# A change to a kernel

A Trainium2 kernel in raw Bass. Each change is traced through the code before it is run; then its result is given, and at the end why.

## The inputs

From the reference program:

~~~python
kernel_name = 'mk_gnn_ffn_d1_gnn_r32_9c66ad'
~~~

The reference program's inputs, by name, type and shape:

~~~text
x: float32 [3125, 256]
src: int32 [53125]
dst: int32 [53125]
L0_gnn_gcn_W: float32 [256, 256]
L0_gnn_gcn_b: float32 [256]
L0_gnn_lin_W: float32 [256, 256]
L0_gnn_lin_b: float32 [256]
L0_gnn_gate_W: float32 [256, 256]
L0_gnn_gate_b: float32 [256]
L0_gnn_bn_gamma: float32 [256]
L0_gnn_bn_beta: float32 [256]
L0_ffn_Wr: float32 [256, 8]
L0_ffn_br: float32 [8]
L0_ffn_ln_g: float32 [8, 256]
L0_ffn_ln_b: float32 [8, 256]
L0_ffn_W1: float32 [8, 256, 1024]
L0_ffn_b1: float32 [8, 1024]
L0_ffn_W2: float32 [8, 1024, 256]
L0_ffn_b2: float32 [8, 256]
~~~

## The kernel

This version passes the check below. Parts that the changes do not touch are left out, as marked.

~~~python
from contextlib import ExitStack
import concourse.bass as bass
from concourse import mybir
P = 128
F32, F16, I32 = mybir.dt.float32, mybir.dt.float16, mybir.dt.int32
ALU = mybir.AluOpType
ACT = mybir.ActivationFunctionType
AX = mybir.AxisListType.X
EPS = 1e-5
WINDOW = 64
SLOTS = 13
BASES = 8
PART = 10
OH = 6
SLOT_ROWS = 256
U = 2
LOW = 64
XN_SCALE = 1024.0
EXPONENT = 0x7F800000
def build_gnn_moe(nc, x, src, dst, gcn_W, gcn_b, lin_W, lin_b, gate_W, gate_b, bn_gamma, bn_beta,
                  Wr, br, ln_g, ln_b, W1, b1, W2, b2, out):
    N, D = x.shape
    E, _, H = W1.shape
    EDGES = src.shape[0]
    NT = -(-N // P)
    NPAD = NT * P
    KD, KH = D // P, H // P
    LAST = N - (NT - 1) * P
    BODY = 2 * SLOTS
    ET = BODY * 2 * E
    ROWS = ET // 4
    FULL = EDGES // (4 * P)
    TAIL = EDGES - FULL * 4 * P
    XG = (NT - 1) // 4
    CH = 400
    NCH = NPAD // CH
    ST = (2 * N + E * (SLOT_ROWS - 1)) // SLOT_ROWS
    SC = ST * SLOT_ROWS // P
    NB = ST // U
    HIGH = NPAD // LOW
    HIGH_POOL = 18
    DUMP = 2 * NPAD
    EW = E * KD * H
    assert KD == 2 and ET * P >= EDGES and FULL == ROWS - 1 and 0 < TAIL <= 4 * P and ROWS <= P
    assert ST % U == 0 and NPAD % CH == 0 and (LOW + HIGH) * ET <= 4 * EW - 2 * KD * D and NPAD < 2 ** 15
    assert 2 * LOW == P and SLOT_ROWS == 2 * P
    CB1, CG = 0, E * KH
    CB = CG + E * KD
    CV = CB + E * KD
    PROWS = CV + 5 * KD
    t_dram = nc.dram_tensor("message_table", (NPAD, 2 * D), F16, kind="Internal").ap()
    xnT_dram = nc.dram_tensor("xnT_table", (P, KD, NPAD), F32, kind="Internal").ap()
    dinv_dram = nc.dram_tensor("dinv_row", (NT, P), F32, kind="Internal").ap()
    xn_dram = nc.dram_tensor("token_table", (NPAD, 2 * D), F16, kind="Internal").ap()
    y_dram = nc.dram_tensor("expert_rows", (DUMP + SC * P, D), F32, kind="Internal").ap()
    with ExitStack() as ctx:
        def sb(name, shape, dt):
            return ctx.enter_context(nc.sbuf_tensor(name, shape, dt))
        def sem(name):
            return ctx.enter_context(nc.semaphore(name))
        WALL = sb("WALL", [P, 4 * EW], F16)
# ... lines 62 to 68 left out
        A = sb("A", [P, KD * NPAD], F32)
        B = sb("B", [P, KD * NPAD], F32)
        R = sb("R", [P, SLOTS * D], F32)
        S = sb("S", [P, KD * H], F32)
        AT = A[:].rearrange("p (k n) -> p k n", k=KD)
        BT = B[:].rearrange("p (k n) -> p k n", k=KD)
        BR = B[:].rearrange("p (t d) -> p t d", d=D)
        RS = R[:].rearrange("p (s d) -> p s d", d=D)
# ... lines 77 to 91 left out
        XN = [RS[:, 7, :], RS[:, 8, :]]
        XS = [RS[:, i, :] for i in (9, 10, 2, 3)]
        TS = [RS[:, 11, :], RS[:, 12, :]]
        TH = [RS[:, i, :].bitcast(F16) for i in (0, 1, 4, 5)]
# ... lines 96 to 114 left out
        npass_f, npass_i = small[0:1, 0:1], small[0:1, 1:4].bitcast(I32)
        wam, wmax = small[:, 4:5], small[:, 5:6]
        wp2 = small[:, 6:7]
        wsc = small[:, 7:8]
        epst = small[:, 8:9]
        halfb = small[:, 9:11]
        bmv = small[:, 12:16].rearrange("p (k v) -> p k v", k=KD)
        bsq, brs, bsc, bbi = small[:, 16:18], small[:, 18:20], small[:, 20:22], small[:, 22:24]
        iota_p = small[:, 24:25]
        zsc, zinv = small[:, 27:28], small[:, 28:29]
        lnb = small[:, 29:31]
        bnew = small[:, 56:56 + KH]
        wam2 = small[:, 25:26]
        wamr = small[:, 26:27]
        sc1, shs, sc2 = small[:, 32:32 + E], small[:, 40:40 + E], small[:, 48:48 + E]
        svx = A[:, 22 * P:22 * P + 6 * NT].rearrange("p (t v) -> p t v", v=6)
        bsv = R[:, NPAD:NPAD + KD * NCH * 6].rearrange("p (k c v) -> p k c v", k=KD, v=6)
        svh = RS[:, 10, 0:6 * NT].rearrange("p (t v) -> p t v", v=6)
        nst = sb("nst", [P, 8, NT], F32)
        oh = nst[:].rearrange("p a t -> p (a t)")[:, 0:OH * WINDOW // 2].bitcast(F16).rearrange("p (i w) -> p i w", i=OH)
        HN = [RS[:, 0, :], RS[:, 1, :]]
        V = [RS[:, 2, :], RS[:, 3, :]]
        VT = [RS[:, 4, :], RS[:, 5, :]]
        XH = [RS[:, i, :].bitcast(F16) for i in (6, 7, 0, 1)]
        WrS = RS[:, 8, 0:KD * E].rearrange("p (k e) -> p k e", k=KD)
        brS = RS[:, 8, 16:16 + E]
        NE = NT * E
        def rt(i):
            return A[:, i * 256:i * 256 + NE].rearrange("p (t e) -> p t e", e=E)
        tri = A[:, 20 * 256:20 * 256 + P]
        valid = A[:, 21 * 256:21 * 256 + NT]
        far = A[:, 21 * 256 + 32:21 * 256 + 32 + NT]
        iota16 = A[:, 22 * 256:22 * 256 + P // 2].bitcast(F16)
        LO = R[:, 0:NT * P].bitcast(F16).rearrange("p (t n) -> p t n", n=P)
        V2 = A[:, 0:2 * NT * SC].bitcast(F16).rearrange("p (v t n) -> p v t n", v=2, n=SC)
        lt16 = A[:, 22 * 256 + 64:22 * 256 + 64 + 2 * NT].bitcast(F16).rearrange("p (v t) -> p v t", v=2)
        wts = route[:, 0:2 * NT].rearrange("p (k t) -> p k t", k=2)
        gidx = route[:, 2 * NT:2 * NT + SC].bitcast(I32)
        sidx = route[:, 2 * NT + SC:2 * NT + 2 * SC].bitcast(I32)
        exp_i = route[:, 2 * NT + 2 * SC:2 * NT + 2 * SC + ST].bitcast(I32)
        g0 = 2 * NT + 2 * SC + ST
        gi = route[:, g0:g0 + 4].bitcast(I32)
        si = route[:, g0 + 4:g0 + 8].bitcast(I32)
        XT16 = [A[:, 512 * i:512 * (i + 1)].bitcast(F16).rearrange("p (v k t) -> p v k t", v=2, k=KD) for i in range(2)]
        HF = A[:, 1024:3072]
        HHI = A[:, 3072:4096].bitcast(F16)
        HLO = A[:, 4096:5120].bitcast(F16)
        XGr = [RS[:, i, :].bitcast(F16) for i in range(4)]
        Y = [RS[:, 4 + i, :] for i in range(4)]
        FIN = [A[:, 2048 * i:2048 * (i + 1)].rearrange("p (t k d) -> p t k d", t=4, k=2) for i in range(3)]
        def ps(name, shape, dt=F32):
            return ctx.enter_context(nc.psum_tensor(name, shape, dt))
        PH = ps("ph", [P, 2048])
        Q = [PH[:, 512 * i:512 * (i + 1)] for i in range(4)]
        G = [PH[:, 0:1024].rearrange("p (m n) -> p m n", m=KD), PH[:, 1024:2048].rearrange("p (m n) -> p m n", m=KD)]
        PA = [ps("pa0", [P, 512]), ps("pa1", [P, 512])]
        PB = ps("pb", [P, 512])
        P16 = ps("p16", [P, 1024], F16)
        MS = [PA[0], PA[1], Q[1], Q[2]]
        SPANS = ((0, 3), (3, 5), (5, 7), (7, 8))
        def dbc(c0, c1):
            return S[:, KD * D + c0 * CH:KD * D + c1 * CH] if c1 <= 3 else R[:, c0 * CH:c1 * CH]
        s_const0, s_const, s_pads = sem("const0"), sem("const"), sem("pads")
        s_edges, s_xlast, s_par, s_gcnw, s_linw = (sem(n) for n in ("edges", "xlast", "par", "gcnw", "linw"))
        s_x = [sem(f"xin{i}") for i in range(4)]
        s_edge_f, s_tmin, s_edge_T, s_tmin_bc, s_span_T = (
            sem(n) for n in ("edge_f", "tmin", "edge_T", "tmin_bc", "span_T"))
        s_dve = sem("dve_chain")
        s_edges_done, s_masks, s_hist, s_degsq, s_dinv = (
            sem(n) for n in ("edges_done", "masks", "hist", "degsq", "dinv"))
        s_par_T, s_params, s_mean, s_sq = (sem(n) for n in ("par_T", "params", "mean", "sq"))
        s_xn, s_xT, s_xTc, s_xw, s_ts, s_thi, s_tlo, s_tT, s_z0 = (
            sem(n) for n in ("xn", "xT", "xTc", "xw", "ts", "thi", "tlo", "tT", "z0"))
        s_hi_masks = sem("hi_masks")
        s_gmax, s_gmax_pe = sem("gmax"), sem("gmax_pe")
        s_t_st = [sem(f"t_st{i}") for i in range(4)]
        s_xs_st = [sem(f"xs_st{i}") for i in range(4)]
        s_dinv_T, s_dinv_Tc, s_dinv_st = (sem(n) for n in ("dinv_T", "dinv_Tc", "dinv_st"))
        s_slot = [sem(f"slot{i}") for i in range(SLOTS)]
        s_idx, s_hold, s_oh, s_msg, s_zadd, s_passb, s_passgo = (
            sem(n) for n in ("idx", "hold", "oh", "msg", "zadd", "passb", "passgo"))
        s_xnT_ld, s_xl, s_xlc = (sem(n) for n in ("xnT_ld", "xl", "xlc"))
        s_w_ld, s_w_bias, s_w_fold, s_w_am, s_w_amT, s_w_amr, s_w_bc, s_w_sc, s_w_hi, s_w_lo, s_w_sc0, s_w_am0, s_lnb, s_brow, s_browT = (
            sem(n) for n in ("w_ld", "w_bias", "w_fold", "w_am", "w_amT", "w_amr", "w_bc", "w_sc", "w_hi", "w_lo",
                             "w_sc0", "w_am0", "lnb", "brow", "browT"))
        s_gathered, s_gate_ld = sem("gathered"), sem("gate_ld")
        s_dbc = {c0: sem(f"dbc{c0}") for c0, c1 in SPANS}
        s_zs, s_tanh, s_gate, s_sig, s_dx, s_dxg, s_mix, s_h = (
            sem(n) for n in ("zs", "tanh", "gate", "sig", "dx", "dxg", "mix", "h"))
        s_bnsq, s_bn = sem("bnsq"), sem("bn")
        s_hn, s_hT, s_x2 = (sem(n) for n in ("hn", "hT", "x2"))
        s_xpad2, s_wr = sem("xpad2"), sem("wr")
        s_var, s_sq1, s_v2, s_sq2 = (sem(n) for n in ("var", "sq1", "v2", "sq2"))
        s_v, s_vT, s_vTc, s_log, s_xhi, s_xlo = (sem(n) for n in ("v", "vT", "vTc", "log", "xhi", "xlo"))
        s_xh_st = [sem(f"xh_st{i}") for i in range(4)]
        s_tri, s_sh, s_exp, s_msum, s_cnt, s_onehots, s_perm, s_routed = (
            sem(n) for n in ("tri", "sh", "exp", "msum", "cnt", "onehots", "perm", "routed"))
        s_b2 = sem("b2")
        s_xg = [sem(f"xg{i}") for i in range(4)]
        s_sc = [sem(f"sc{i}") for i in range(4)]
        s_gcopy, s_xgT, s_xt, s_h1, s_gelu, s_hs, s_y, s_yr = (
            sem(n) for n in ("gcopy", "xgT", "xt", "h1", "gelu", "hs", "y", "yr"))
        s_yload = [sem(f"yload{i}") for i in range(3)]
        s_fin0, s_fin, s_out = sem("fin0"), sem("fin"), sem("out")
        block = ctx.enter_context(nc.Block())
        ds = bass.ds
        def over_tiles(engine, step):
            for t in range(4):
                step(lambda d: t - d, t)
            with engine.Fori(1, NT // 4) as g:
                for i in range(4):
                    step(lambda d: g * 4 + (i - d), i)
            for t in range(NT // 4 * 4, NT + 3):
                step(lambda d: t - d, t % 4)
        def exists(t):
            return not isinstance(t, int) or 0 <= t < NT
        def since(t, n):
            return not isinstance(t, int) or t >= n
        def ring_full(engine, sems):
            for i in range(4):
                engine.wait_ge(sems[i], 16 * ((NT - i + 3) // 4))
        @block.sync
        def _(sp):
            sp.wait_ge(s_pads, 3)
            for rows, v in ((edge_d, dst), (edge_s, src)):
                sp.dma_start(rows[0:FULL, :], v[0:FULL * 4 * P].rearrange("(r c) -> r c", c=4 * P)).then_inc(s_edges, 16)
                sp.dma_start(rows[FULL:FULL + 1, 0:TAIL],
                             v[FULL * 4 * P:EDGES].rearrange("(r c) -> r c", r=1)).then_inc(s_edges, 16)
            for i in range(4):
                sp.dma_start(BR[:, i * XG:(i + 1) * XG, :],
                             x[i * XG * P:(i + 1) * XG * P, :].rearrange("(t p) d -> p t d", p=P)).then_inc(s_x[i], 16)
            sp.dma_start(BR[0:LAST, NT - 1, :], x[(NT - 1) * P:N, :]).then_inc(s_xlast, 16)
            sp.dma_start(gcnW, gcn_W.rearrange("(k p) n -> p k n", p=P)).then_inc(s_gcnw, 16)
            sp.dma_start(linWv, lin_W.rearrange("(k p) n -> p k n", p=P)).then_inc(s_linw, 16)
            def store_tile(t, i):
                sp.wait_ge(s_xTc, t + 1)
                sp.dma_start(xnT_dram[:, :, ds(t * P, P)], XS[i].rearrange("p (k n) -> p k n", k=KD)).then_inc(s_xs_st[i], 16)
                sp.wait_ge(s_tlo, t + 1)
                sp.dma_start(t_dram[ds(t * P, P), :], TH[i]).then_inc(s_t_st[i], 16)
            with sp.Fori(0, NT // 4) as g:
                for i in range(4):
                    store_tile(g * 4 + i, i)
            store_tile(NT - 1, 0)
            sp.wait_ge(s_dinv_Tc, 1)
            sp.dma_start(dinv_dram[:, :], XN[1][0:NT, 0:P]).then_inc(s_dinv_st, 16)
            ring_full(sp, s_xs_st)
            sp.wait_ge(s_xn, NT)
            sp.dma_start(BT, xnT_dram[:, :, :]).then_inc(s_xnT_ld, 16)
            sp.wait_ge(s_xw, NT)
            with sp.Fori(0, E) as e:
                sp.wait_ge(s_w_lo, e + 1)
                sp.dma_start(SW1, W1[ds(e, 1), :, :].rearrange("a (k p) h -> p (a k) h", p=P)).then_inc(s_w_ld, 16)
# ... lines 267 to 273 left out
            for c0, c1 in SPANS:
                if c0:
                    sp.wait_ge(s_gathered, 1)
                sp.dma_start(dbc(c0, c1), dinv_dram.rearrange("t p -> (t p)")[c0 * CH:c1 * CH]
                             .rearrange("(a n) -> a n", a=1).to_broadcast([P, (c1 - c0) * CH])).then_inc(s_dbc[c0], 16)
            sp.wait_ge(s_h, NCH)
            sp.wait_ge(s_xpad2, 1)
# ... lines 281 to 284 left out
            sp.dma_start(WrS, Wr.rearrange("(k p) e -> p k e", p=P)).then_inc(s_wr, 16)
            sp.dma_start(brS, br.rearrange("(a e) -> a e", a=1).to_broadcast([P, E])).then_inc(s_wr, 16)
            sp.dma_start(S[:], b2.rearrange("(a e) d -> a (e d)", a=1).to_broadcast([P, E * D])).then_inc(s_b2, 16)
            def store_token(t, i):
                sp.wait_ge(s_xlo, t + 1)
                sp.dma_start(xn_dram[ds(t * P, P), :], XH[i]).then_inc(s_xh_st[i], 16)
            with sp.Fori(0, NT // 4) as g:
                for i in range(4):
# ... lines 293 to 296 left out
            def load_y(g, i):
                sp.dma_start(FIN[i], y_dram[ds(g * 8 * P, 8 * P), :].rearrange("(t p k) d -> p t k d", p=P, k=2)
                             ).then_inc(s_yload[i], 16)
            def store_out(g):
                sp.wait_ge(s_fin, g * 4 + 4)
                sp.dma_start(out[ds(g * 4 * P, 4 * P), :].rearrange("(t p) d -> p t d", p=P),
                             BR[:, ds(g * 4, 4), :]).then_inc(s_out, 16)
# ... lines 304 to 314 left out
            sp.wait_ge(s_out, 16 * (NT // 4 + 1))
            ring_full(sp, s_t_st)
        @block.gpsimd
        def _(pool):
# ... lines 319 to 334 left out
            for j in range(HIGH_POOL):
                last = pool.tensor_scalar(mask_hi[:, j, :], hi16, float(j), None, ALU.is_equal)
            last.then_inc(s_hi_masks, 1)
            ring_full(pool, s_t_st)
            pool.wait_ge(s_edges_done, 1)
            pool.wait_ge(s_tT, NT)
            pool.wait_ge(s_dinv_st, 16)
            ring_full(pool, s_xs_st)
            def gather_body(n0, round0):
                for r in range(2):
                    pool.wait_ge(s_idx, round0 + (r + 1))
                    for j in range(SLOTS):
                        pool.wait_ge(s_msg, n0 + (r * SLOTS + j + 1))
                        pool.sem_inc(s_hold, 1)
                        pool.indirect_dma_start(
                            out=RS[:, j, :].bitcast(F16), out_offset=None, in_=t_dram[:, :],
                            in_offset=bass.IndirectOffsetOnAxis(ap=idx_ring[:, r * SLOTS + j:r * SLOTS + j + 1], axis=0),
                        ).then_inc(s_slot[j], 16)
            with pool.Fori(0, 2 * E) as b:
                gather_body(b * BODY, b * 2)
            pool.wait_ge(s_edges_done, 1)
            npass = pool.value_load(npass_i[:, 2:3], min_val=1, max_val=NPAD // WINDOW)
            with pool.If(npass > 1):
                with pool.Fori(1, npass) as w:
                    with pool.Fori(0, 2 * E) as b:
                        gather_body(w * ET + b * BODY, w * (4 * E + 1) + b * 2)
            pool.wait_ge(s_xlc, KD * NCH)
            for c in range(NCH):
                z = AT[:, :, c * CH:(c + 1) * CH]
                pool.wait_ge(s_tanh, c + 1)
                pool.wait_ge(s_gate, c + 1)
                pool.tensor_tensor(z, z, BT[:, :, c * CH:(c + 1) * CH], ALU.subtract).then_inc(s_dx, 1)
            pool.wait_ge(s_h, NCH)
            pool.memset(BR[:, NT - 1, :], 0.0).then_inc(s_xpad2, 1)
            pool.wait_ge(s_hn, NT)
            pool.affine_select(out=tri, in_=ones[:], compare_op=ALU.is_gt, fill=0.0, base=0,
                               pattern=[[1, P]], channel_multiplier=-1).then_inc(s_tri, 1)
            pool.affine_select(out=valid, in_=ones[:, 0:NT], compare_op=ALU.is_ge, fill=0.0, base=N - 1,
                               pattern=[[-P, NT]], channel_multiplier=-1).then_inc(s_tri, 1)
            slot_id = A[:, 21 * 256 + 64:21 * 256 + 64 + SC]
            pool.iota(slot_id, pattern=[[P, SC]], base=DUMP, channel_multiplier=1,
                      allow_small_or_imprecise_dtypes=True).then_inc(s_tri, 1)
            pool.iota(iota16, pattern=[[1, P]], base=0, channel_multiplier=0,
                      allow_small_or_imprecise_dtypes=True).then_inc(s_tri, 1)
            pool.wait_ge(s_routed, 1)
            ring_full(pool, s_xh_st)
            def gather_x(n, i, count, first):
                if not first:
                    pool.wait_ge(s_xgT, n - 1)
                pool.tensor_copy(gi[:, 2 * i:2 * i + 2], gidx[:, ds(n * 2, 2)]).then_inc(s_gcopy, 1)
                pool.wait_ge(s_gcopy, count)
                pool.sem_inc(s_hold, 1)
                for h in range(2):
                    j = 2 * i + h
                    pool.indirect_dma_start(out=XGr[j], out_offset=None, in_=xn_dram[:, :],
                                            in_offset=bass.IndirectOffsetOnAxis(ap=gi[:, j:j + 1], axis=0)
                                            ).then_inc(s_xg[j], 16)
            def scatter_y(n, b, i, count, first):
                if not first:
                    for h in range(2):
                        pool.wait_ge(s_sc[2 * i + h], b * 16)
                pool.tensor_copy(si[:, 2 * i:2 * i + 2], sidx[:, ds(n * 2, 2)]).then_inc(s_gcopy, 1)
                pool.wait_ge(s_gcopy, count)
                for h in range(2):
                    j = 2 * i + h
                    pool.wait_ge(s_yr, n * 2 + h + 1)
                    pool.sem_inc(s_hold, 1)
                    pool.indirect_dma_start(out=y_dram[:, :],
                                            out_offset=bass.IndirectOffsetOnAxis(ap=si[:, j:j + 1], axis=0),
                                            in_=Y[j], in_offset=None).then_inc(s_sc[j], 16)
            def turn(b, first, gathers):
                for i in range(U):
                    n = b * U + i
                    if i < gathers:
                        gather_x(n + 3, 1 - i, n * 2 + 4, False)
                        scatter_y(n, b, i, n * 2 + 5, first)
                    else:
                        scatter_y(n, b, i, n + ST + 1, first)
# ... lines 413 to 420 left out
        def _(act):
# ... lines 422 to 480 left out
            for c in range(NCH + 4):
# ... lines 482 to 487 left out
                if 0 <= c - 2 < NCH:
                    act.wait_ge(s_gate, c - 2 + 1)
                    for m in range(KD):
                        g = G[c % 2][:, m, 0:CH]
                        last = act.activation(g, g, ACT.Tanh, bias=halfb[:, m:m + 1], scale=0.5)
                    last.then_inc(s_sig, 1)
                if 0 <= c - 4 < NCH:
# ... lines 495 to 498 left out
            act.activation(bsq, bmv[:, :, 1:2].rearrange("p k a -> p (k a)"), ACT.Sqrt, bias=epst).then_inc(s_bnsq, 1)
            act.wait_ge(s_bn, 1)
            def norm_tile(t, i, first):
                if not first:
                    act.wait_ge(s_hT, t - 1)
                for m in range(KD):
                    last = act.activation(HN[i][:, m * P:(m + 1) * P], AT[:, m, ds(t * P, P)], ACT.Identity,
                                          bias=bbi[:, m:m + 1], scale=bsc[:, m:m + 1])
                last.then_inc(s_hn, 1)
            for i in range(2):
                norm_tile(i, i, True)
            with act.Fori(1, NT // 2) as g:
                for i in range(2):
                    norm_tile(g * 2 + i, i, False)
            norm_tile(NT - 1, 0, False)
            act.wait_ge(s_var, 1)
            act.activation(nst[:, 3, :], nst[:, 2, :], ACT.Sqrt, bias=epst, scale=1.0 / D).then_inc(s_sq1, 1)
            act.wait_ge(s_v2, 1)
            act.activation(nst[:, 5, :], nst[:, 4, :], ACT.Sqrt, bias=epst, scale=1.0 / D).then_inc(s_sq2, 1)
            def token_step(tile, s):
                t, i = tile(0), s % 2
                if exists(t):
                    act.wait_ge(s_v, t + 1)
                    if since(t, 4):
                        act.wait_ge(s_xh_st[s], (t - s) * 4)
                    act.activation(XH[s][:, 0:D], V[i], ACT.Copy).then_inc(s_xhi, 1)
                    act.wait_ge(s_vT, t + 1)
                    if since(t, 2):
                        act.wait_ge(s_log, t - 1)
                    act.activation(VT[i], PA[i][:, 0:D], ACT.Copy).then_inc(s_vTc, 1)
            over_tiles(act, token_step)
            act.wait_ge(s_sh, 1)
            act.activation(rt(1), rt(1), ACT.Exp).then_inc(s_exp, 1)
            act.wait_ge(s_routed, 1)
            def turn(b, first):
                for i in range(U):
                    n = b * U + i
                    e = act.value_load(exp_i[0:1, ds(n, 1)], min_val=0, max_val=E - 1)
                    act.wait_ge(s_xgT, n + 1)
                    if not first:
                        act.wait_ge(s_h1, (n - 1) * 4)
                    act.activation(XT16[i].rearrange("p v k t -> p (v k t)"), P16[:], ACT.Copy).then_inc(s_xt, 1)
                    for c in range(KH):
                        if c % 2 == 0:
                            act.wait_ge(s_h1, n * 4 + (c // 2 + 1))
                        if c % 4 == 0 and not (first and i == 0):
                            act.wait_ge(s_hs, n * 4 + (c // 2 - 2))
                        act.activation(HF[:, c * SLOT_ROWS:(c + 1) * SLOT_ROWS], PH[:, c * SLOT_ROWS:(c + 1) * SLOT_ROWS],
                                       ACT.Gelu, bias=params[:, ds(e * KH + c, 1)],
                                       scale=sc1[:, ds(e, 1)]).then_inc(s_gelu, 1)
            turn(0, True)
            with act.Fori(1, NB) as b:
                turn(b, False)
        @block.tensor
        def _(pe):
            pe.wait_ge(s_const, 6)
            pe.wait_ge(s_edge_f, 2)
            for k, rows in enumerate((edge_df, edge_sf)):
                for c in range(4):
                    last = pe.transpose(Q[k][:, c * ROWS:(c + 1) * ROWS], rows[0:ROWS, c * P:(c + 1) * P],
                                        ident[0:ROWS, 0:ROWS])
                last.then_inc(s_edge_T, 1)
            pe.wait_ge(s_tmin, 5)
            for c in range(4):
                last = pe.matmul(Q[2][:, c * ROWS:(c + 1) * ROWS], tmin_w[0:ROWS, c * P:(c + 1) * P],
                                 ident[0:ROWS, 0:ROWS], start=True, stop=True)
            last.then_inc(s_tmin_bc, 1)
# ... lines 566 to 608 left out
            def sums(n0, round0, step=None):
                for k in range(BODY):
# ... lines 611 to 621 left out
                    last.then_inc(s_msg, 1)
            pe.sem_inc(s_msg, SLOTS)
            pe.wait_ge(s_linw, 16)
            pe.wait_ge(s_xnT_ld, 16)
            pe.wait_ge(s_params, 1)
            def top(u):
                pe.wait_ge(s_w_am, u + 1)
                pe.transpose(PB[0:1, 128:256], wam, ident[:]).then_inc(s_w_amT, 1)
            def spread(u):
                pe.wait_ge(s_w_amr, u + 1)
                pe.matmul(PB[:, 256:257], ones[0:1, :], wamr[0:1, :], start=True, stop=True).then_inc(s_w_bc, 1)
# ... lines 633 to 662 left out
                def step(k):
                    if k == 9:
                        top(e + E)
                    if k == 12:
                        spread(e + E)
# ... lines 668 to 683 left out
            def rows_of(t, i, first):
                pe.wait_ge(s_hn, t + 1)
                if not first:
                    pe.wait_ge(s_x2, t - 1)
                for k in range(KD):
                    last = pe.transpose(PA[i][:, k * P:(k + 1) * P], HN[i][:, k * P:(k + 1) * P], ident[:])
                last.then_inc(s_hT, 1)
            for i in range(2):
                rows_of(i, i, True)
            with pe.Fori(1, NT // 2) as g:
                for i in range(2):
                    rows_of(g * 2 + i, i, False)
            rows_of(NT - 1, 0, False)
            pe.wait_ge(s_wr, 32)
            def token_step(tile, s):
                t, i = tile(0), s % 2
                if exists(t):
                    pe.wait_ge(s_v, t + 1)
                    if since(t, 2):
                        pe.wait_ge(s_vTc, t - 1)
                    for k in range(KD):
                        last = pe.transpose(PA[i][:, k * P:(k + 1) * P], V[i][:, k * P:(k + 1) * P], ident[:])
                    last.then_inc(s_vT, 1)
                t, i = tile(1), (s - 1) % 2
                if exists(t):
                    pe.wait_ge(s_vTc, t + 1)
                    for k in range(KD):
                        last = pe.matmul(PB[:, ds(t * E, E)], VT[i][:, k * P:(k + 1) * P], WrS[:, k, :],
                                         start=(k == 0), stop=(k == KD - 1))
                    last.then_inc(s_log, 1)
            pe.wait_ge(s_x2, NT)
            over_tiles(pe, token_step)
            pe.wait_ge(s_msum, 1)
            pe.wait_ge(s_tri, 4)
            pe.matmul(Q[0][:, 0:NE], tri, rt(6).rearrange("p t e -> p (t e)"), start=True, stop=True)
            pe.matmul(Q[1][:, 0:NE], ones[:], rt(6).rearrange("p t e -> p (t e)"), start=True, stop=True).then_inc(s_cnt, 1)
            for n in range(2 * NT):
                if n % PART == 0:
                    pe.wait_ge(s_onehots, n // PART + 1)
                mm = pe.matmul(Q[2][:, 0:2 * SC].rearrange("p (v t) -> p v t", v=2), LO[:, n, :], V2[:, :, n, :],
                               start=(n == 0), stop=(n == 2 * NT - 1))
            mm.then_inc(s_perm, 1)
            pe.wait_ge(s_routed, 1)
            def tokens_T(n, b, i, first):
                for h in range(2):
                    pe.wait_ge(s_xg[2 * i + h], (b + 1) * 16)
                if not first:
                    pe.wait_ge(s_xt, n)
                for h in range(2):
                    for q in range(4):
                        last = pe.transpose(P16[:, q * SLOT_ROWS + h * P:q * SLOT_ROWS + (h + 1) * P],
                                            XGr[2 * i + h][:, q * P:(q + 1) * P], ident16[:])
                last.then_inc(s_xgT, 1)
            def up(n, e, i, first):
                pe.wait_ge(s_xt, n + 1)
                for c in range(KH):
                    if not first and c % 2 == 0:
                        pe.wait_ge(s_gelu, (n - 1) * KH + (c + 2))
                    q = 0
                    for k in range(KD):
                        for w, v in ((W1hi, 0), (W1hi, 1), (W1lo, 0)):
                            last = pe.matmul(PH[:, c * SLOT_ROWS:(c + 1) * SLOT_ROWS],
                                             w[:, ds(e, 1), k, c * P:(c + 1) * P].rearrange("p a h -> p (a h)"),
                                             XT16[i][:, v, k, :], start=(q == 0), stop=(q == 3 * KD - 1))
                            q += 1
                    if c % 2 == 1:
                        last.then_inc(s_h1, 1)
            def down(n, e, first):
                if not first:
                    pe.wait_ge(s_yr, n * 2)
                for half in range(2):
                    pe.wait_ge(s_hs, n * 4 + 2 * (half + 1))
                    for c in range(half * KH // 2, (half + 1) * KH // 2):
# ... lines 757 to 763 left out
            def expert(n):
                return pe.value_load(exp_i[0:1, ds(n, 1)], min_val=0, max_val=E - 1)
            def turn(b, first, last):
                before = None if first else expert(b * U - 1)
                es = [expert(b * U + i) for i in range(U)]
                for i in range(U):
                    n = b * U + i
                    if not (last and i == U - 1):
                        tokens_T(n + 1, b if i < U - 1 else b + 1, 1 - i, False)
                    up(n, es[i], i, first and i == 0)
                    if i or not first:
                        down(n - 1, es[i - 1] if i else before, first)
# ... lines 776 to 782 left out
        def _(dve):
            made = [0]
            def link(ins):
                made[0] += 1
                ins.then_inc(s_dve, 1)
                dve.wait_ge(s_dve, made[0])
# ... lines 789 to 801 left out
            def tiles_of(v):
                return v.rearrange("p (q c) -> p q c", c=4)
            def rows4(q):
                return q[:, 0:ET].rearrange("p (c q) -> p q c", c=4)
            dve.wait_ge(s_edge_T, 2)
            dve.tensor_copy(tiles_of(src_i[:, 0:ET]), rows4(Q[1]))
# ... lines 808 to 824 left out
            link(dve.tensor_copy(params[:], PB[:, 0:PROWS]))
            dve.tensor_scalar(halfb, params[:, CV + 2 * KD:CV + 3 * KD], 0.5, None, ALU.mult).then_inc(s_params, 1)
            dve.sem_inc(s_edges_done, 1)
            dve.tensor_copy(ident16[:], ident[:])
            def combine(sv):
                m_e, q_e, m_o, q_o = (sv[:, :, v:v + 1].rearrange("p t a -> p (t a)") for v in (1, 2, 4, 5))
                dve.tensor_tensor(nst[:, 0, :], m_e, m_o, ALU.add)
                dve.tensor_tensor(nst[:, 2, :], q_e, q_o, ALU.add)
                link(dve.tensor_tensor(nst[:, 1, :], m_e, m_o, ALU.subtract))
                link(dve.tensor_tensor(nst[:, 1, :], nst[:, 1, :], nst[:, 1, :], ALU.mult))
                dve.tensor_scalar(nst[:, 0, :], nst[:, 0, :], 0.5, None, ALU.mult)
                return dve.scalar_tensor_tensor(out=nst[:, 2, :], in0=nst[:, 1, :], scalar=D / 4.0, in1=nst[:, 2, :],
                                                op0=ALU.mult, op1=ALU.add)
            dve.wait_ge(s_gcnw, 16)
            dve.tensor_reduce(wam, S[:, 0:KD * D], AX, ALU.max, apply_absolute_value=True).then_inc(s_gmax, 1)
            for j in range(LOW):
                dve.tensor_scalar(mask_lo[:, j, :], lo16, float(j), None, ALU.is_equal)
            for j in range(HIGH_POOL, HIGH):
                last = dve.tensor_scalar(mask_hi[:, j, :], hi16, float(j), None, ALU.is_equal)
            last.then_inc(s_masks, 1)
            dve.wait_ge(s_gmax_pe, 1)
# ... lines 846 to 882 left out
            def onehot(n0, c0, k):
                dve.wait_ge(s_msg, n0 + (SLOTS - OH + 1 + k))
                dve.tensor_scalar(oh[:, k % OH, :], iota_w[:], dst_rel[:, ds(c0 + k, 1)], None, ALU.is_equal).then_inc(s_oh, 1)
            def add(n0, base, k):
                dve.wait_ge(s_msg, n0 + (SLOTS + k + 1))
                dve.wait_ge(s_zadd, n0 + (k + 4))
                z = AT[:, :, ds(base, WINDOW)]
                dve.tensor_tensor(z, z, MS[k % 4][:, 0:KD * WINDOW].rearrange("p (m w) -> p m w", m=KD),
                                  ALU.add).then_inc(s_zadd, 1)
            def indices(b, r):
                dve.tensor_copy(idx_ring[:, r * SLOTS:(r + 1) * SLOTS],
                                src_i[:, ds(b * BODY + r * SLOTS, SLOTS)]).then_inc(s_idx, 1)
# ... lines 895 to 912 left out
            def row_max(u):
                dve.wait_ge(s_w_amT, u + 1)
                dve.tensor_reduce(wamr[0:1, :], PB[0:1, 128:256], AX, ALU.max).then_inc(s_w_amr, 1)
            def scale(u):
                dve.wait_ge(s_w_bc, u + 1)
                dve.tensor_scalar(wmax, PB[:, 256:257], 1e-30, None, ALU.max).then_inc(s_w_sc0, 1)
                dve.wait_ge(s_w_sc0, u * 3 + 1)
                dve.tensor_scalar(wp2.bitcast(I32), wmax.bitcast(I32), EXPONENT, None, ALU.bitwise_and).then_inc(s_w_sc0, 1)
                dve.wait_ge(s_w_sc0, u * 3 + 2)
                dve.reciprocal(wmax, wp2).then_inc(s_w_sc0, 1)
                dve.wait_ge(s_w_sc0, u * 3 + 3)
            def low_part(u, dest, hi):
                dve.wait_ge(s_w_hi, u + 1)
                dve.scalar_tensor_tensor(out=dest, in0=S[:], scalar=wsc, in1=hi, op0=ALU.mult,
                                         op1=ALU.subtract).then_inc(s_w_lo, 1)
            indices(0, 0)
            dve.sem_inc(s_zadd, 4)
            dve.wait_ge(s_z0, NT)
            dve.sem_inc(s_w_lo, 1)
            with dve.Fori(0, E) as e:
                bcol = params[:, ds(e * KH, KH)]
# ... lines 934 to 978 left out
            with dve.If(npass > 1):
                with dve.Fori(1, npass) as w:
# ... lines 981 to 985 left out
                    indices(0, 0)
                    dve.sem_inc(s_passgo, 1)
                    with dve.Fori(0, 2 * E) as b:
                        adds(w * ET + b * BODY, b)
            dve.wait_ge(s_zadd, npass * ET + 4)
            dve.sem_inc(s_gathered, 1)
            for c in range(NCH):
                if c in s_dbc:
# ... lines 994 to 1024 left out
            def x2_tile(t, i):
                v = BR[:, ds(t, 1), :].rearrange("p a d -> p (a d)")
                dve.wait_ge(s_hT, t + 1)
                dve.tensor_tensor(v, v, PA[i][:, 0:D], ALU.add).then_inc(s_x2, 1)
                dve.wait_ge(s_x2, t + 1)
                return dve.bn_stats(svh[:, ds(t, 1), :].rearrange("p a v -> p (a v)"), v)
            for q in range(4):
                dve.wait_ge(s_x[q], 32)
# ... lines 1033 to 1046 left out
            def token_step(tile, s):
                t, i = tile(0), s % 2
                if exists(t):
                    if since(t, 2):
                        dve.wait_ge(s_vT, t - 1)
                        dve.wait_ge(s_xlo, t - 1)
                    dve.tensor_scalar(V[i], BR[:, ds(t, 1), :].rearrange("p a d -> p (a d)"), nst[:, 0, ds(t, 1)],
                                      nst[:, 7, ds(t, 1)], ALU.subtract, ALU.mult).then_inc(s_v, 1)
                t, i = tile(1), (s - 1) % 4
                if exists(t):
                    dve.wait_ge(s_xhi, t + 1)
                    dve.tensor_tensor(XH[i][:, D:2 * D], V[i % 2], XH[i][:, 0:D], ALU.subtract).then_inc(s_xlo, 1)
            over_tiles(dve, token_step)
            def bc_e(v):
                return v.rearrange("p (t a) -> p t a", a=1).to_broadcast([P, NT, E])
            def bc_t(v, n=E):
                return v.rearrange("p (a e) -> p a e", a=1).to_broadcast([P, NT, n])
            m1, zs, p1, p2 = nst[:, 1, :], nst[:, 2, :], nst[:, 3, :], nst[:, 4, :]
            i1, i2, pos = nst[:, 6, :], nst[:, 7, :], nst[:, 0, :]
            L, EX, PR, EQ, O1, O2, CHOSEN = (rt(i) for i in range(7))
            TOT, INC, SL, TMP = rt(7), rt(8), rt(9), rt(10)
            dve.wait_ge(s_log, NT)
            dve.wait_ge(s_wr, 32)
            dve.wait_ge(s_tri, 4)
            link(dve.tensor_scalar(nst[:, 5, :], nst[:, 5, :], 1.0 / XN_SCALE, None, ALU.mult))
            link(dve.tensor_tensor(L, PB[:, 0:NE].rearrange("p (t e) -> p t e", e=E), bc_e(nst[:, 5, :]), ALU.mult))
# ... lines 1073 to 1079 left out
            def choose(one, best, index):
                link(dve.tensor_reduce(best, PR, AX, ALU.max))
                link(dve.tensor_tensor(EQ, PR, bc_e(best), ALU.is_equal))
                link(dve.scalar_tensor_tensor(out=EQ, in0=EQ, scalar=-float(E), in1=bc_t(iota[:, E:2 * E]),
                                              op0=ALU.mult, op1=ALU.add))
                link(dve.tensor_reduce(index, EQ, AX, ALU.min))
                link(dve.tensor_tensor(one, bc_t(iota[:, 0:E]), bc_e(index), ALU.is_equal))
            choose(O1, p1, i1)
            link(dve.scalar_tensor_tensor(out=PR, in0=O1, scalar=-2.0, in1=PR, op0=ALU.mult, op1=ALU.add))
            choose(O2, p2, i2)
            link(dve.tensor_tensor(zs, p1, p2, ALU.add))
            link(dve.reciprocal(zs, zs))
            dve.tensor_tensor(wts[:, 0, :], p1, zs, ALU.mult)
            dve.tensor_tensor(wts[:, 1, :], p2, zs, ALU.mult)
            link(dve.tensor_tensor(CHOSEN, O1, O2, ALU.add))
            dve.tensor_tensor(CHOSEN, CHOSEN, bc_e(valid), ALU.mult).then_inc(s_msum, 1)
            dve.wait_ge(s_cnt, 1)
            link(dve.tensor_copy(TOT.rearrange("p t e -> p (t e)").rearrange("p (e t) -> p e t", e=E),
                                 Q[1][:, 0:NE].rearrange("p (t e) -> p e t", e=E)))
            tot = TOT.rearrange("p t e -> p (t e)").rearrange("p (e t) -> p e t", e=E)
            inc = INC.rearrange("p t e -> p (t e)").rearrange("p (e t) -> p e t", e=E)
            for e in range(E):
                last = dve.tensor_tensor_scan(inc[:, e, :], ones[:, 0:NT], tot[:, e, :], 0.0, ALU.mult, ALU.add)
            link(last)
            work = A[:, 24 * 256:24 * 256 + 8 * E]
            cf, ci, ti, te, tend, tst = (work[:, E * a:E * (a + 1)] for a in range(6))
            link(dve.tensor_scalar(cf, inc[:, :, NT - 1:NT].rearrange("p e a -> p (e a)"), float(SLOT_ROWS - 1), None, ALU.add))
            link(dve.tensor_copy(ci.bitcast(I32), cf))
            link(dve.tensor_scalar(ti.bitcast(I32), ci.bitcast(I32), SLOT_ROWS.bit_length() - 1, None,
                                   ALU.arith_shift_right))
            link(dve.tensor_copy(te, ti.bitcast(I32)))
            link(dve.tensor_tensor_scan(tend, ones[:, 0:E], te, 0.0, ALU.mult, ALU.add))
            link(dve.tensor_tensor(tst, tend, te, ALU.subtract))
            link(dve.tensor_scalar(tst, tst, float(SLOT_ROWS), None, ALU.mult))
            link(dve.tensor_tensor(SL, inc.rearrange("p e t -> p t e"), tot.rearrange("p e t -> p t e"), ALU.subtract))
            link(dve.tensor_tensor(SL, SL, Q[0][:, 0:NE].rearrange("p (t e) -> p t e", e=E), ALU.add))
            link(dve.tensor_tensor(SL, SL, bc_t(tst), ALU.add))
            link(dve.tensor_scalar(far, valid, -float(P * P * P), float(P * P * P), ALU.mult, ALU.add))
            lane = rt(11).rearrange("p t e -> p (t e)")[:, 0:2 * NT]
            tile_of = rt(12).rearrange("p t e -> p (t e)")[:, 0:2 * NT]
            posi = rt(13).rearrange("p t e -> p (t e)")[:, 0:2 * NT].bitcast(I32)
            pi2 = rt(14).rearrange("p t e -> p (t e)")[:, 0:2 * NT].bitcast(I32)
            for k, one in enumerate((O1, O2)):
                link(dve.tensor_tensor(TMP, SL, one, ALU.mult))
                link(dve.tensor_reduce(pos, TMP, AX, ALU.add))
                link(dve.tensor_tensor(pos, pos, far, ALU.add))
                link(dve.tensor_copy(posi.rearrange("p (t k) -> p t k", k=2)[:, :, k:k + 1],
                                     pos.rearrange("p (t a) -> p t a", a=1)))
            link(dve.tensor_scalar(pi2, posi, P - 1, None, ALU.bitwise_and))
            link(dve.tensor_copy(lane, pi2))
            link(dve.tensor_scalar(pi2, posi, P.bit_length() - 1, None, ALU.arith_shift_right))
            link(dve.tensor_copy(tile_of, pi2))
            link(dve.tensor_copy(lt16[:, 0, :], lane))
            link(dve.tensor_copy(lt16[:, 1, :], tile_of))
            ring_full(dve, s_xh_st)
            def spread_to(v, n):
                return v.rearrange("p (t a) -> p t a", a=1).to_broadcast([P, PART, n])
            for c in range(2 * NT // PART):
                r = slice(c * PART, (c + 1) * PART)
                dve.tensor_tensor(LO[:, r, :], spread_to(lt16[:, 0, r], P),
                                  iota16.rearrange("p (a n) -> p a n", a=1).to_broadcast([P, PART, P]), ALU.is_equal)
                link(dve.tensor_tensor(V2[:, 1, r, :], spread_to(lt16[:, 1, r], SC),
                                       iota16[:, 0:SC].rearrange("p (a n) -> p a n", a=1).to_broadcast([P, PART, SC]),
                                       ALU.is_equal))
                link(dve.tensor_tensor(V2[:, 0, r, :], V2[:, 1, r, :], spread_to(iota16[:, c * PART + 1:(c + 1) * PART + 1], SC),
                                       ALU.mult))
                dve.tensor_scalar(V2[:, 1, r, :], V2[:, 1, r, :], iota_p, None, ALU.mult).then_inc(s_onehots, 1)
            ef = rt(15).rearrange("p t e -> p (t e)")[:, 0:ST]
            link(dve.tensor_scalar(ef, iota[:, 0:ST], tend[:, 0:1], None, ALU.is_ge))
            for e in range(1, E):
                link(dve.scalar_tensor_tensor(out=ef, in0=iota[:, 0:ST], scalar=tend[:, e:e + 1], in1=ef,
                                              op0=ALU.is_ge, op1=ALU.add))
            dve.tensor_scalar(exp_i, ef, float(E - 1), None, ALU.min)
            dve.wait_ge(s_perm, 1)
            v1, lane_s = Q[2][:, 0:SC], Q[2][:, SC:2 * SC]
            sf = [rt(16 + a).rearrange("p t e -> p (t e)")[:, 0:SC] for a in range(4)]
            slot_id = A[:, 21 * 256 + 64:21 * 256 + 64 + SC]
            filled, vi, vh, tok = sf
            link(dve.tensor_scalar(filled, v1, 0.0, None, ALU.is_gt))
            link(dve.tensor_scalar(vi.bitcast(I32), v1, -1.0, 0.0, ALU.add, ALU.max))
            link(dve.tensor_scalar(vh.bitcast(I32), vi.bitcast(I32), 1, None, ALU.arith_shift_right))
            link(dve.tensor_copy(tok, vh.bitcast(I32)))
            link(dve.scalar_tensor_tensor(out=tok, in0=tok, scalar=float(P), in1=lane_s, op0=ALU.mult, op1=ALU.add))
            dve.tensor_copy(gidx, tok)
            link(dve.tensor_scalar(vh.bitcast(I32), vi.bitcast(I32), 1, None, ALU.bitwise_and))
            link(dve.tensor_copy(vi, vh.bitcast(I32)))
            link(dve.scalar_tensor_tensor(out=vi, in0=tok, scalar=2.0, in1=vi, op0=ALU.mult, op1=ALU.add))
            link(dve.tensor_tensor(vi, vi, slot_id, ALU.subtract))
            link(dve.tensor_tensor(vi, vi, filled, ALU.mult))
            link(dve.tensor_tensor(vi, vi, slot_id, ALU.add))
            dve.tensor_copy(sidx, vi).then_inc(s_routed, 1)
            dve.wait_ge(s_b2, 16)
            dve.wait_ge(s_routed, 1)
            def expert(n):
                return dve.value_load(exp_i[0:1, ds(n, 1)], min_val=0, max_val=E - 1)
            def result(n, e, b, i, first):
                for h in range(2):
                    j = 2 * i + h
                    if h == 0:
                        dve.wait_ge(s_y, n * 2 + 2)
                    if not first:
                        dve.wait_ge(s_sc[j], b * 16)
                    dve.scalar_tensor_tensor(out=Y[j], in0=PA[h][:, 0:D], scalar=sc2[:, ds(e, 1)],
                                             in1=b2bc[:, ds(e, 1), :].rearrange("p a d -> p (a d)"),
                                             op0=ALU.mult, op1=ALU.add).then_inc(s_yr, 1)
            def split(n, e, half, first):
                c0, c1 = half * KH // 2 * SLOT_ROWS, (half + 1) * KH // 2 * SLOT_ROWS
                dve.wait_ge(s_gelu, n * KH + (half + 1) * KH // 2)
                if not first:
                    dve.wait_ge(s_y, n * 2 + (half - 1))
                dve.tensor_scalar(HHI[:, c0:c1], HF[:, c0:c1], shs[:, ds(e, 1)], None, ALU.mult).then_inc(s_hs, 1)
                dve.wait_ge(s_hs, n * 4 + (2 * half + 1))
                dve.scalar_tensor_tensor(out=HLO[:, c0:c1], in0=HF[:, c0:c1], scalar=shs[:, ds(e, 1)],
                                         in1=HHI[:, c0:c1], op0=ALU.mult, op1=ALU.subtract).then_inc(s_hs, 1)
            def step(n, e, before, b, i, first_tile, first_turn):
                split(n, e, 0, first_tile)
                if not first_tile:
                    result(n - 1, before, b, 1 - i, first_turn)
                split(n, e, 1, first_tile)
# ... lines 1199 to 1208 left out
            def final(t, y, rows):
                o = BR[0:rows, ds(t, 1), :].rearrange("p a d -> p (a d)")
                dve.scalar_tensor_tensor(out=o, in0=y[0:rows, 0, :], scalar=wts[0:rows, 0, ds(t, 1)], in1=o,
                                         op0=ALU.mult, op1=ALU.add).then_inc(s_fin0, 1)
                dve.wait_ge(s_fin0, t + 1)
                dve.scalar_tensor_tensor(out=o, in0=y[0:rows, 1, :], scalar=wts[0:rows, 1, ds(t, 1)], in1=o,
                                         op0=ALU.mult, op1=ALU.add).then_inc(s_fin, 1)
# ... lines 1216 to 1221 left out
_INS = ['x', 'src', 'dst', 'L0_gnn_gcn_W', 'L0_gnn_gcn_b', 'L0_gnn_lin_W', 'L0_gnn_lin_b', 'L0_gnn_gate_W',
        'L0_gnn_gate_b', 'L0_gnn_bn_gamma', 'L0_gnn_bn_beta', 'L0_ffn_Wr', 'L0_ffn_br', 'L0_ffn_ln_g', 'L0_ffn_ln_b',
        'L0_ffn_W1', 'L0_ffn_b1', 'L0_ffn_W2', 'L0_ffn_b2']
def kernel(**inputs):
# ... lines 1226 to 1231 left out
    for name in _INS:
        a = _np.ascontiguousarray(inputs[name])
        arrays[f"in_{name}"] = a
        args.append(nc.dram_tensor(f"in_{name}", a.shape, _mybir.dt.from_np(a.dtype), kind="ExternalInput").ap())
    args.append(nc.dram_tensor("out_0", inputs["x"].shape, _mybir.dt.float32, kind="ExternalOutput").ap())
    build_gnn_moe(nc, *args)
    r = _run(nc, [arrays], core_ids=[0])
    return r.results[0]["out_0"]
~~~

## The check

Each version is built for the chip and then run in the instruction-level simulator with its race detector on. The run must end, and the outputs must be finite and agree with the reference within bounds. A version can fail by a data race, a semaphore race, a deadlock, NaN or inf, wrong values, a read of memory that it has not written, or a refusal by the build. The simulator fills memory that was never written with NaN and refuses most reads of bytes that still belong to an earlier tile. The race detector takes semaphore waits and drains, with what follows from them, as order. Queue order serves between TensorE's matmuls and transposes, except in the row-tile case below; on another engine it does not order a compute instruction's write after an earlier compute instruction's read, whatever the distance. It also counts as data races, when nothing orders them, two engines on one PSUM bank and 32-partition quadrant, reads included; two matmuls from different row tiles of one tiling mode into one bank and quadrant; and two Pool instructions in which different Q7 cores both read or both write the same 16 partitions, the cores being counted from each operand's start partition. A wait on an engine's compute instruction covers its earlier compute instructions. Most reads of SBUF or PSUM bytes last written under another tensor's name are refused, padding included.

## Change 1, to the kernel above

~~~diff
--- before.py
+++ after.py
@@ -11,6 +11,7 @@
 SLOTS = 13
 BASES = 8
 PART = 10
+LO_DVE = 2
 OH = 6
 SLOT_ROWS = 256
 U = 2
@@ -145,6 +146,7 @@
         valid = A[:, 21 * 256:21 * 256 + NT]
         far = A[:, 21 * 256 + 32:21 * 256 + 32 + NT]
         iota16 = A[:, 22 * 256:22 * 256 + P // 2].bitcast(F16)
+        lane = rt(11).rearrange("p t e -> p (t e)")[:, 0:2 * NT]
         LO = R[:, 0:NT * P].bitcast(F16).rearrange("p (t n) -> p t n", n=P)
         V2 = A[:, 0:2 * NT * SC].bitcast(F16).rearrange("p (v t n) -> p v t n", v=2, n=SC)
         lt16 = A[:, 22 * 256 + 64:22 * 256 + 64 + 2 * NT].bitcast(F16).rearrange("p (v t) -> p v t", v=2)
@@ -210,6 +212,7 @@
         s_tri, s_sh, s_exp, s_msum, s_cnt, s_onehots, s_perm, s_routed = (
             sem(n) for n in ("tri", "sh", "exp", "msum", "cnt", "onehots", "perm", "routed"))
         s_b2 = sem("b2")
+        s_lanes = sem("lanes")
         s_xg = [sem(f"xg{i}") for i in range(4)]
         s_sc = [sem(f"sc{i}") for i in range(4)]
         s_gcopy, s_xgT, s_xt, s_h1, s_gelu, s_hs, s_y, s_yr = (
@@ -230,6 +233,8 @@
             return not isinstance(t, int) or 0 <= t < NT
         def since(t, n):
             return not isinstance(t, int) or t >= n
+        def spread_to(v, n):
+            return v.rearrange("p (t a) -> p t a", a=1).to_broadcast([P, PART, n])
         def ring_full(engine, sems):
             for i in range(4):
                 engine.wait_ge(sems[i], 16 * ((NT - i + 3) // 4))
@@ -376,6 +381,13 @@
                       allow_small_or_imprecise_dtypes=True).then_inc(s_tri, 1)
             pool.iota(iota16, pattern=[[1, P]], base=0, channel_multiplier=0,
                       allow_small_or_imprecise_dtypes=True).then_inc(s_tri, 1)
+            pool.wait_ge(s_tri, 4)
+            pool.wait_ge(s_lanes, 1)
+            ring_full(pool, s_xh_st)
+            for c in range(LO_DVE, 2 * NT // PART):
+                for n in range(c * PART, (c + 1) * PART):
+                    last = pool.tensor_scalar(LO[:, n, :], iota16, lane[:, n:n + 1], None, ALU.is_equal)
+                last.then_inc(s_lanes, 1)
             pool.wait_ge(s_routed, 1)
             ring_full(pool, s_xh_st)
             def gather_x(n, i, count, first):
@@ -529,6 +541,7 @@
             over_tiles(act, token_step)
             act.wait_ge(s_sh, 1)
             act.activation(rt(1), rt(1), ACT.Exp).then_inc(s_exp, 1)
+            act.activation(halfb, halfb, ACT.Gelu)
             act.wait_ge(s_routed, 1)
             def turn(b, first):
                 for i in range(U):
@@ -720,6 +733,8 @@
             for n in range(2 * NT):
                 if n % PART == 0:
                     pe.wait_ge(s_onehots, n // PART + 1)
+                    if n // PART >= LO_DVE:
+                        pe.wait_ge(s_lanes, 2 + n // PART - LO_DVE)
                 mm = pe.matmul(Q[2][:, 0:2 * SC].rearrange("p (v t) -> p v t", v=2), LO[:, n, :], V2[:, :, n, :],
                                start=(n == 0), stop=(n == 2 * NT - 1))
             mm.then_inc(s_perm, 1)
@@ -1115,7 +1130,6 @@
             link(dve.tensor_tensor(SL, SL, Q[0][:, 0:NE].rearrange("p (t e) -> p t e", e=E), ALU.add))
             link(dve.tensor_tensor(SL, SL, bc_t(tst), ALU.add))
             link(dve.tensor_scalar(far, valid, -float(P * P * P), float(P * P * P), ALU.mult, ALU.add))
-            lane = rt(11).rearrange("p t e -> p (t e)")[:, 0:2 * NT]
             tile_of = rt(12).rearrange("p t e -> p (t e)")[:, 0:2 * NT]
             posi = rt(13).rearrange("p t e -> p (t e)")[:, 0:2 * NT].bitcast(I32)
             pi2 = rt(14).rearrange("p t e -> p (t e)")[:, 0:2 * NT].bitcast(I32)
@@ -1132,12 +1146,12 @@
             link(dve.tensor_copy(lt16[:, 0, :], lane))
             link(dve.tensor_copy(lt16[:, 1, :], tile_of))
             ring_full(dve, s_xh_st)
-            def spread_to(v, n):
-                return v.rearrange("p (t a) -> p t a", a=1).to_broadcast([P, PART, n])
+            dve.sem_inc(s_lanes, 1)
             for c in range(2 * NT // PART):
                 r = slice(c * PART, (c + 1) * PART)
-                dve.tensor_tensor(LO[:, r, :], spread_to(lt16[:, 0, r], P),
-                                  iota16.rearrange("p (a n) -> p a n", a=1).to_broadcast([P, PART, P]), ALU.is_equal)
+                if c < LO_DVE:
+                    dve.tensor_tensor(LO[:, r, :], spread_to(lt16[:, 0, r], P),
+                                      iota16.rearrange("p (a n) -> p a n", a=1).to_broadcast([P, PART, P]), ALU.is_equal)
                 link(dve.tensor_tensor(V2[:, 1, r, :], spread_to(lt16[:, 1, r], SC),
                                        iota16[:, 0:SC].rearrange("p (a n) -> p a n", a=1).to_broadcast([P, PART, SC]),
                                        ALU.is_equal))
~~~

### Trace

**Step 1. Hunks, in order.**
- Constant `LO_DVE = 2`.
- `lane` moves up to the shared views: `rt(11)...[:, 0:2 * NT]`, a view of `A`.
- New semaphore `s_lanes`.
- `spread_to` moves to the block's shared helpers.
- Pool gains waits on `s_tri`, `s_lanes` and `s_xh_st`, then writes `LO[:, n, :]` from `iota16` and `lane[:, n:n + 1]`, incrementing `s_lanes` once per chunk.
- ACT gains an in-place Gelu on `halfb`, two columns of `small`.
- PE gains waits on `s_lanes` for chunks from `LO_DVE` on.
- DVE loses its local `lane` and `spread_to`, gains `dve.sem_inc(s_lanes, 1)`, and writes `LO` only for `c < LO_DVE`.

**Step 2. Sizes.** `S` has `KD * H` columns, and `S[:]` receives a `[P, E * D]` broadcast. D is 256 because `KD == 2`. `PH` has 2048 columns, and `HF = A[:, 1024:3072]` holds `KH * SLOT_ROWS` of them, so KH = 8, H = 1024 and E = 8. `NPAD % 400 == 0` with NPAD a multiple of 128 makes NPAD a multiple of 3200. `R` has 13 × 256 = 3328 columns and `LO` takes `NT * P` of them, so NPAD = 3200 and NT = 25. `ST = (2N + 2040) // 256` with N in 3073..3200 gives 31 or 32, and `ST % U == 0` leaves 32, so SC = 64. There are 2·NT / PART = 5 chunks: DVE builds `LO` for 0 and 1, Pool for 2, 3 and 4.

**Step 3. The semaphore counts.** DVE adds 1 to `s_lanes`, and Pool adds 1 after each of its three chunks. Pool's `wait_ge(s_lanes, 1)` precedes its own increments, so only DVE's can meet it. PE waits for 2 at n = 20, 3 at n = 30 and 4 at n = 40, which are 1 plus one, two and three Pool chunks. Pool's increments come from one queue, and each follows DVE's. The counts agree and no wait has two possible sources.

**Step 4. Can it hang?** DVE reaches `sem_inc(s_lanes, 1)` after `wait_ge(s_cnt, 1)`. PE gives `s_cnt` after `wait_ge(s_tri, 4)`, and Pool has issued its two `affine_select` and two `iota` instructions before its new waits. `s_routed` comes from DVE after `s_perm`, which needs Pool's chunks, and Pool builds those before it waits for `s_routed`. There is no cycle.

**Step 5. Does DVE's bare `sem_inc` signal too early?** PSUM's page in the Trainium skill warns that an increment on a sequencer-only instruction is not a completion signal. Here the preceding compute is `link(dve.tensor_copy(lt16[:, 1, :], tile_of))`, and `link` waits on `s_dve` for that instruction before the sequencer goes on. `link(dve.tensor_copy(lane, pi2))` is earlier still and also awaited. `lane` is therefore complete when Pool passes its wait. The first read of `lane` has a writer, under `A`.

**Step 6. Is Pool's `LO` area free?** Each n takes 64 fp32 columns of `R`. Pool's n = 20..49 are columns 1280..3199, rows 5 to 12 of `RS`.
- Row 5 is `VT[1]`, read by PE's router matmuls. DVE waited `s_log` for NT before the signal.
- Rows 6 and 7 are `XH[0]` and `XH[1]`. Their stores are covered by `ring_full(pool, s_xh_st)`.
- Row 8 holds `WrS`, covered by `s_log`, and `brS`, whose printed consumers do not include the omitted lines 1073–1079. Any DVE read there precedes the awaited link.
- Row 10 is `svh`, DVE's own, with the same cover.

DVE's `LO` chunks 0 and 1 are columns 0..1279, disjoint from Pool's. These writes are ordered.

**Step 7. Operands and neighbours on Pool.** `LO` and `iota16` are fp16 in SBUF, and `lane[:, n:n + 1]` is a `[P, 1]` fp32 pointer scalar. Nothing touches PSUM. All operands start at partition 0, so each core stays on its own 16 partitions. `wait_ge(s_tri, 4)` covers the `iota16` write before its reads. Legal.

**Step 8. ACT's Gelu on `halfb`.** Its earlier readers are the Tanh activations, also on ACT, and queue order alone would not protect the write. Those carry `then_inc(s_sig, 1)`, and later ACT waits on DVE results such as `s_bn` and `s_v` follow the consumption of the gate. No printed later line reads `halfb`. The DVE write of it was signalled by `s_params`. This looks like a table preload, and its values feed nothing printed.

**Step 9. How long must `lane` live, and who else owns those columns?** Previously `lane` was copied into `lt16` at `A` column 22·256 + 64 = 5696, and every one-hot read used `lt16`. Now Pool reads `lane` itself. `rt(11)` starts at 11·256 = 2816, so `lane` is `A` columns 2816..2865.

`V2 = A[:, 0:2 * NT * SC]` is columns 0..3199, since 2·25·64 = 3200. Its v = 0 half occupies 0..1599 and its v = 1 half 1600..3199, each t taking 32 fp32 columns. Column 2816 is (2816 − 1600) / 32 = 38, so `lane` lies under `V2[:, 1, 38, :]` (2816..2847) and `V2[:, 1, 39, :]` (2848..2879).

**Step 10. Running DVE's loop against that.**
- c = 0: `V2[:, 1, 0:10, :]` is columns 1600..1919, and the v = 0 part is 0..319. No overlap with `lane`.
- c = 2: the v = 1 part is 2240..2559. No overlap.
- c = 3: `V2[:, 1, 30:40, :]` is 2560..2879, which covers all 50 columns of `lane`. Both the `is_equal` write and the later `iota_p` multiply land there.
- c = 4: 2880..3199. No overlap.

**Step 11. Does anything hold DVE at c = 3 until Pool has read `lane`?** Within the loop DVE waits only through `link` on `s_dve`, its own chain. `s_onehots` is its outgoing signal. Every increment Pool makes on `s_lanes` is waited on by PE only, and DVE's next wait on PE is `dve.wait_ge(s_perm, 1)`, after the loop. Pool's reads `lane[:, n:n + 1]` for n = 20..49 start after the signal that DVE sends just before its loop. The write at c = 3 and those 30 reads are unordered in either direction, so the suspicion stands. If DVE arrives first, the remaining reads get one-hot fp16 pairs as lane numbers and the permutation is wrong too.

**Step 12. Forecast.** The semaphores balance, no cycle exists, the operands are legal, and Pool's `LO` writes are ordered. What remains is DVE's `V2[:, 1, 30:40, :]` write over `A` 2560..2879 while Pool reads `lane` at 2816..2865 with no wait between them. The missing order is there on every schedule, so the detector should report a data race. Wrong values depend on timing and rank second.

Verdict before the run: it fails with a data race (chance of passing: 4 in 100).

### Result

The version failed with a data race.

~~~text
RaceCondition: Single-core race (core 0)
WRITE(A) without proper synchronization with prior op READ(A) which is Pool instruction #463, but this WRITE is only synchronized with Pool instructions through #462.
Prior Instruction I-783 :  PL TensorScalarPtr wait:S[xh_st3]>=96 out=[dt.float16@R_set+2560:[[6656, 128], [1, 128]]] in=[dt.float16@A_set+11264:[[12800, 128], [1, 128]], dt.float32@A_set+2836:[[6400, 128], [1, 1]]] op0=AluOpType.is_equal reverse0=False op1=AluOpType.bypass reverse1=False apply_transpose=False is_tensor_scalar_addr=False is_scalar_tensor_tensor=False is_tensor_tensor_scan=False negate_second_output=False 
Current Instruction I-8813 : DVE TensorTensor out=[dt.float16@A_set+5120:[[12800, 128], [1, 640]]] in=[dt.float16@A_set+11472:[[12800, 128], [1, 10], [0, 64]], dt.float16@A_set+11264:[[12800, 128], [0, 10], [1, 64]]] op=AluOpType.is_equal  update:S[dve_chain]++1
~~~

## Trying a fix

Step 11 found this: Pool's I-783 reads `lane` at `A` column 2836 (n = 20). DVE's I-8813 writes 640 fp16 from 5120, columns 2560..2879, at c = 3. `lane` needs columns outside `V2`; `rt(23)` gives 5888..5937 and leaves the two engines free to overlap.

~~~diff
--- before.py
+++ after.py
@@ -147,5 +147,5 @@
         far = A[:, 21 * 256 + 32:21 * 256 + 32 + NT]
         iota16 = A[:, 22 * 256:22 * 256 + P // 2].bitcast(F16)
-        lane = rt(11).rearrange("p t e -> p (t e)")[:, 0:2 * NT]
+        lane = rt(23).rearrange("p t e -> p (t e)")[:, 0:2 * NT]
         LO = R[:, 0:NT * P].bitcast(F16).rearrange("p (t n) -> p t n", n=P)
         V2 = A[:, 0:2 * NT * SC].bitcast(F16).rearrange("p (v t n) -> p v t n", v=2, n=SC)
~~~

Columns 5888..5937 lie past `V2`, `iota16` and `lt16` and before `work` at 6144, so no printed write meets Pool's reads. A later load into `FIN[2]` follows them through `s_lanes`, `s_perm` and `s_routed`. No count changes. The risk is a left-out line that uses these columns, or a second race behind the first, such as one over `R` or `halfb`; both look unlikely. Chance of passing: 88 in 100.

The patched version passed the check.

The pass confirms that moving `lane` to `A` columns 5888..5937 leaves no race that the check reports; the patched version was not run on a chip. It cures the fault: the shared columns are gone and no wait is added. The waits before the `FIN[2]` load are in left-out lines, so its order after Pool's reads rests on those lines and on the pass. The move gives up no overlap and no part of the change. A DVE wait for 4 on `s_lanes` before c = 3 would also order the write, at the price of overlap.

## Why change 1 failed

Accesses by two engines to the same bytes, one of them a write, need an order between them, from semaphore waits or drains and what follows from them. The check gives this rule, and the Trainium skill's architecture overview calls unsynced concurrent access to the same memory a real hazard.

Before the change only DVE read `lane`, in `link(dve.tensor_copy(lt16[:, 0, :], lane))`, awaited before the loop.

On a chip harm is possible (not run): the overview calls unsynchronised access a real hazard, and a late Pool read would take one-hot bits as lanes.

The trace in hindsight. The forecast was right, and steps 9 to 11 decided it.

Step 6 (`brS`) and step 8 (Tanh's results consumed before `halfb` is rewritten) rest partly on left-out lines. The patched version keeps those lines and passes, which settles those two doubts for this checker.

To carry over. When a second engine begins to read a scratch tensor, recheck every later write over those columns: the old owner may already reuse them, and a start signal alone does not order that reuse after the new reads.
